# A change to a kernel

A Trainium2 kernel in raw Bass. Each change is traced through the code before it is run; then its result is given, and at the end why.

## The inputs

From the reference program:

~~~python
kernel_name = 'mk_flamingo_gated_d1_seqx_r2_8d81c7'
~~~

The reference program's inputs, by name, type and shape:

~~~text
x: float32 [8, 512, 512]
ctx_1024: float32 [8, 512, 512]
mask_BxS2_ik0: int32 [8, 512]
g_xattn: float32 [1]
g_ffn: float32 [1]
L0_xattn_gamma: float32 [512]
L0_xattn_ctx_gamma: float32 [512]
L0_xattn_Wq: float32 [512, 1024]
L0_xattn_Wkv: float32 [512, 128]
L0_xattn_Wout: float32 [1024, 512]
L0_xattn_Wff1: float32 [512, 4096]
L0_xattn_Wff2: float32 [2048, 512]
L0_ffn_slot_query: float32 [1, 16, 512]
L0_ffn_d_Wq: float32 [512, 512]
L0_ffn_d_Wk: float32 [512, 512]
L0_ffn_d_Wv: float32 [512, 512]
L0_ffn_d_Wo: float32 [512, 512]
L0_ffn_d_bq: float32 [512]
L0_ffn_d_bk: float32 [512]
L0_ffn_d_bv: float32 [512]
L0_ffn_d_bo: float32 [512]
L0_ffn_c_Wq: float32 [512, 512]
L0_ffn_c_Wk: float32 [512, 512]
L0_ffn_c_Wv: float32 [512, 512]
L0_ffn_c_Wo: float32 [512, 512]
L0_ffn_c_bq: float32 [512]
L0_ffn_c_bk: float32 [512]
L0_ffn_c_bv: float32 [512]
L0_ffn_c_bo: float32 [512]
L0_ffn_e_ln_g: float32 [16, 512]
L0_ffn_e_ln_b: float32 [16, 512]
L0_ffn_e_W1: float32 [16, 512, 2048]
L0_ffn_e_b1: float32 [16, 2048]
L0_ffn_e_Wg: float32 [16, 512, 2048]
L0_ffn_e_bg: float32 [16, 2048]
L0_ffn_e_W2: float32 [16, 2048, 512]
L0_ffn_e_b2: float32 [16, 512]
~~~

## The kernel

This version passes the check below. Parts that the changes do not touch are left out, as marked.

~~~python
import concourse.bass as bass
from concourse import mybir
from contextlib import ExitStack
F32 = mybir.dt.float32
F32R = mybir.dt.float32r
I32 = mybir.dt.int32
ALU = mybir.AluOpType
ACT = mybir.ActivationFunctionType
AX = mybir.AxisListType
P = 128
B, S, D = 8, 512, 512
KT = D // P
TT = S // P
H, DH = 16, 64
HP = H // 2
FF = 2048
NS, E = 16, 16
SH, SD = 16, 32
HS = SH * NS
EPS = 1e-5
MASKED = -1e30
def plain(ap):
    return ap.bitcast(F32)
def products(hi_lo_w, hi_lo_m):
    (w_hi, w_lo), (m_hi, m_lo) = hi_lo_w, hi_lo_m
    return ((w_hi, m_hi), (w_hi, m_lo), (w_lo, m_hi))
class Memory:
    def __init__(self, nc, stage, whole, taken=None):
        self.nc, self.stage, self.whole, self.taken = nc, stage, whole, taken
    def sbuf(self, name, shape, dtype=F32):
        return self.stage.enter_context(self.nc.sbuf_tensor(name, shape, dtype))
    def bank(self, name):
        return self.stage.enter_context(self.nc.psum_tensor(name, [P, 512], F32))
    def sem(self, name):
        if self.taken is None:
            return self.whole.enter_context(self.nc.semaphore(name))
# ... lines 37 to 53 left out
def load_piece(sp, place, xnT_d, pair, i, arrival):
    k, tok = i // TT, slice(i % TT * P, (i % TT + 1) * P)
    for part, t in enumerate(place):
        for j in range(2):
            sp.dma_start(plain(t[:, 2 * j:2 * j + 2, :]), xnT_d[part, 2 * pair + j, :, k::2, tok]).then_inc(arrival, 16)
def keep_piece(sp, place, t_d, pair, i, stored):
    k, tok = i // TT, slice(i % TT * P, (i % TT + 1) * P)
    for part, t in enumerate(reversed(place)):
        sp.dma_start(t_d[pair, :, :, part, k, tok].rearrange("w p s -> p w s"), plain(t[:, :, :])).then_inc(stored, 16)
# ... lines 63 to 84 left out
def several_blocks(nc, whole, taken, I, ident, gates, x1_d, x1_out_of_first, x1_stores):
    with ExitStack() as stage:
        mem = Memory(nc, stage, whole, taken)
# ... lines 88 to 109 left out
        prob, pT = mem.sbuf("all_prob", [P, S]), mem.sbuf("all_pT", [P, S])
# ... lines 111 to 148 left out
        def tensor(pe):
            begin(pe)
            pe.wait_ge(weights_in, 96)
            with pe.Fori(0, B) as b:
# ... lines 153 to 173 left out
                for n, (i, odd, t) in enumerate(turns):
# ... lines 175 to 184 left out
                    for j in range(TT):
                        last = nc.tensor.matmul(bank[2][:, 0:P], val[:, j, :, :].rearrange("p o v -> p (o v)"), pT[:, j * P:(j + 1) * P],
# ... lines 187 to 212 left out
        def vector(dve):
# ... lines 214 to 216 left out
            with dve.Fori(0, B) as b:
# ... lines 218 to 237 left out
                with dve.Fori(0, HP * TT) as block:
                    for odd in range(2):
# ... lines 240 to 250 left out
                        nc.vector.tensor_copy(pT[:, :], bank[1][:, :]).then_inc(dve_step, 1)
# ... lines 252 to 258 left out
def cross_attention(nc, whole, taken, I, ident, gates, many, first, x1_d, xnT_d, t_d, PIECES):
    x1_out = whole.enter_context(nc.semaphore("x1_out"))
    several_steps = several_blocks(nc, whole, taken, I, ident, gates, x1_d, x1_out, B * (TT * 16))
    with ExitStack() as stage:
        mem = Memory(nc, stage, whole, taken)
# ... lines 264 to 310 left out
        SC, MX, OB = (pair_bank(n) for n in ("att_scores", "att_maxima", "att_out"))
        G = [mem.bank(f"att_general{i}") for i in range(2)]
# ... lines 313 to 325 left out
        flat = lambda ap: ap.rearrange("o b j -> o (b j)")
# ... lines 327 to 337 left out
        g_ready, g_free = mem.sem("g_ready"), mem.sem("g_free")
# ... lines 339 to 347 left out
        order = [("x", 0, k) for k in range(KT)]
        order += [("q", 0, 0), ("q", 0, 1), ("q", 0, 2), ("c", 0, 0), ("q", 0, 3), ("kv", 0, 0)] + [("q", 0, i) for i in range(4, HP)]
        order += [("x", 1, k) for k in range(KT)] + [("c", 1, 0), ("kv", 1, 0)]
        for b in range(B - 1):
            order += [("q", b + 1, i) for i in range(HP)]
            if b + 2 < B:
                order += [("x", b + 2, k) for k in range(KT)] + [("c", b + 2, 0), ("kv", b + 2, 0)]
        use = {what: n for n, what in enumerate(order)}
        bank_of = lambda *what: (SC, MX)[what[2] // 2][:, what[2] % 2, :] if what[:2] == ("x", 0) else G[use[what] % 2]
# ... lines 357 to 363 left out
        with nc.Block() as block:
            @block.sync
            def _(sp):
# ... lines 367 to 371 left out
                def keep_xnT(b):
                    sp.wait_ge(g_free, turned("x", b, KT - 1))
                    for part, t in enumerate((nT_hi, nT_lo)):
                        sp.dma_start(xnT_d[part][b], plain(t[:, :, :])).then_inc(xnT_out, 16)
# ... lines 376 to 378 left out
                def following(b):
                    if b + 1 < B:
                        sp.wait_ge(g_ready, turned("x", b, KT - 1))
                        sp.dma_start(xin[:, :, :], x_v[b + 1]).then_inc(x_in, 16)
                    if b + 1 < B:
                        sp.wait_ge(g_ready, turned("c", b, 0))
# ... lines 385 to 409 left out
                for b in range(B):
# ... lines 411 to 425 left out
                    if b == late:
                        sp.wait_ge(many_ready, 1)
                        sp_many = sp.value_load(many[0:1, 0:1], min_val=0, max_val=1)
                        sp.wait_ge(g_ready, len(order))
# ... lines 430 to 441 left out
            def _(pe):
                def claim(*what):
                    if use[what] >= KT + 2:
                        pe.wait_ge(g_free, use[what] - 1)
                    return bank_of(*what)
                def turn_first():
                    for t in range(TT):
                        pe.wait_ge(x_normed, t + 1)
                        for k in range(KT):
                            last = nc.tensor.transpose(bank_of("x", 0, k)[:, t * P:(t + 1) * P], xin[:, t, k * P:(k + 1) * P], ident[:, :])
                            if t == TT - 1:
                                last.then_inc(g_ready, 1)
                def turn_x(b, k):
# ... lines 455 to 459 left out
                    last.then_inc(g_ready, 1)
                def turn_context(b):
# ... lines 462 to 465 left out
                    last.then_inc(g_ready, 1)
                def keys_values(b):
# ... lines 468 to 470 left out
                    pe.wait_ge(g_free, turned("c", b, 0))
                    n = 0
                    for k in range(KT):
                        for w, c in products((wkv_hi, wkv_lo), (cT_hi, cT_lo)):
# ... lines 475 to 477 left out
                    for k in range(KT):
                        for c, w in products((cT_hi, cT_lo), (wkv_hi, wkv_lo)):
                            last = nc.tensor.matmul(bank[:, P:P + DH], c[:, k, :], w[:, k, P:P + DH], start=n == 0, stop=n == 3 * KT - 1)
                            n += 1
                    last.then_inc(g_ready, 1)
                def queries(b, i):
                    bank = claim("q", b, i)
                    if i == 0 and b:
                        pe.wait_ge(g_free, turned("x", b, KT - 1))
                    n = 0
                    for k in range(KT):
                        if b == 0 and i == 0:
                            pe.wait_ge(g_free, turned("x", 0, k))
# ... lines 491 to 494 left out
                        for w, m in products((wq_hi, wq_lo), (nT_hi, nT_lo)):
                            last = nc.tensor.matmul(bank[:, :], w[:, k, i * P:(i + 1) * P], m[:, k, :], start=n == 0, stop=n == 3 * KT - 1)
                            n += 1
                    last.then_inc(g_ready, 1)
# ... lines 499 to 519 left out
                def pair_scores(b, i):
                    pe.wait_ge(g_free, turned("q", b, i))
# ... lines 522 to 527 left out
                    for n, (kk, q) in enumerate(products((k_hi[b % 2], k_lo[b % 2]), (q_hi, q_lo))):
# ... lines 529 to 534 left out
                def pair_out(b, i):
                    hi, lo = v_hi[b % 2], v_lo[b % 2]
# ... lines 537 to 540 left out
                    for odd in range(2):
                        nc.tensor.matmul(OB[:, odd, :], hi[:, cols[odd]], prob_hi[:, odd, :], start=True, stop=False)
                        nc.tensor.matmul(OB[:, odd, :], lo[:, cols[odd]], prob_hi[:, odd, :], start=False, stop=False)
                    pe.wait_ge(low_probs, b * HP + i + 1)
                    for odd in range(2):
                        last = nc.tensor.matmul(OB[:, odd, :], hi[:, cols[odd]], prob_lo[:, odd, :], start=False, stop=True)
                    last.then_inc(heads_out, 1)
                def output(b, i, tiles=range(TT)):
                    pe.wait_ge(o_done, b * HP + i + 1)
                    banks = out_banks(b)
                    for t in tiles:
                        if i == 0 and b > late:
                            pe.wait_ge(x_added, late * TT + t + 1)
                        if i == 0 and t == 0 and b == late:
                            pe.wait_ge(g_free, len(order))
# ... lines 556 to 559 left out
                        for n, (o, w) in enumerate(products((oT_hi, oT_lo), (wo_hi, wo_lo))):
# ... lines 561 to 575 left out
                nc.tensor.matmul(OB[:, 1, 0:B * TT], ones, flat(is_first), start=True, stop=True).then_inc(firsts_spread, 1)
# ... lines 577 to 637 left out
            def _(act):
                def high_x(b, k):
                    if k == 0 and b:
                        act.wait_ge(xnT_out, b * 32)
                    act.wait_ge(g_ready, turned("x", b, k))
                    nc.scalar.activation(nT_hi[:, k, :], bank_of("x", b, k)[:, :], ACT.Copy, scale=gam[:, 0, k:k + 1]).then_inc(x_hi_done, 1)
                def high_context(b):
                    act.wait_ge(g_ready, turned("c", b, 0))
                    nc.scalar.copy(two(cT_hi[:, :, :]), bank_of("c", b, 0)[:, :]).then_inc(c_hi_done, 1)
                def high_queries(b, i):
                    act.wait_ge(g_ready, turned("q", b, i))
                    nc.scalar.activation(q_hi[:, i, :], bank_of("q", b, i)[:, :], ACT.Copy, scale=q_scale).then_inc(q_hi_done, 1)
# ... lines 650 to 679 left out
                def high_wq(k):
                    act.wait_ge(wq_in[k], 16)
                    nc.scalar.copy(wq_hi[:, k, :], raw_wq[k]).then_inc(wq_hi_done, 1)
# ... lines 683 to 786 left out
            def _(dve):
# ... lines 788 to 818 left out
                def low_x(b, k):
                    dve.wait_ge(x_hi_done, b * KT + k + 1)
                    nc.vector.scalar_tensor_tensor(nT_lo[:, k, :], bank_of("x", b, k)[:, :], gam[:, 0, k:k + 1], plain(nT_hi[:, k, :]),
                                                   ALU.mult, ALU.subtract).then_inc(g_free, 1)
                def low_context(b):
                    dve.wait_ge(c_hi_done, b + 1)
                    nc.vector.tensor_tensor(two(cT_lo[:, :, :]), bank_of("c", b, 0)[:, :], two(plain(cT_hi[:, :, :])), ALU.subtract).then_inc(g_free, 1)
                def keys_values(b):
                    dve.wait_ge(g_ready, turned("kv", b, 0))
                    bank, par = bank_of("kv", b, 0), b % 2
# ... lines 829 to 834 left out
                    nc.vector.tensor_tensor(v_lo[par][:, mid], bank[:, P:P + DH], plain(v_hi[par][:, mid]), ALU.subtract).then_inc(g_free, 1)
# ... lines 836 to 845 left out
                def low_queries(b, i):
                    dve.wait_ge(q_hi_done, b * HP + i + 1)
                    nc.vector.scalar_tensor_tensor(q_lo[:, i, :], bank_of("q", b, i)[:, :], q_scale, plain(q_hi[:, i, :]),
                                                   ALU.mult, ALU.subtract).then_inc(g_free, 1)
# ... lines 850 to 886 left out
                nc.vector.tensor_scalar(flat(live_f), OB[0:1, 1, 0:B * TT], MASKED / 2, None, ALU.is_ge)
# ... lines 888 to 1008 left out
class FirstGroup:
    def __init__(self, nc, whole, plan, I, xnT_d):
        self.nc, self.I, self.xnT_d = nc, I, xnT_d
# ... lines 1012 to 1021 left out
    def places(self):
        HK = KT // 2 * P
        raw = [self.raw[:, 0, :], self.raw[:, 1, HK:], self.raw[:, 1, 0:HK]]
        parts = [[self.w1[:, part, 0:2, :].rearrange("p i n -> p (i n)"), self.w1[:, part, 6, :], self.a21[:, 0, part, :]] for part in range(2)]
        return list(zip(raw, *parts))
    def high_parts(self, act):
        act.wait_ge(self.raw_in, 32)
        for raw, hi, lo in self.places():
            self.nc.scalar.copy(hi, raw).then_inc(self.a_hi, 1)
    def low_parts(self, dve):
        for n, (raw, hi, lo) in enumerate(self.places()):
            dve.wait_ge(self.a_hi, n + 1)
            self.nc.vector.tensor_tensor(lo, raw, plain(hi), ALU.subtract).then_inc(self.first_lo, 1)
def feed_forward(nc, whole, taken, I, gates, early, turned_place, x_stats, load_slot, x1_begun, x1_d, xnT_d, t_d, made_pieces):
    with ExitStack() as stage:
        mem = Memory(nc, stage, whole)
# ... lines 1038 to 1067 left out
        w2_in, w2_kept = ([mem.sem(f"ff_w2_{n}{i}") for i in range(4)] for n in ("in", "kept"))
# ... lines 1069 to 1087 left out
        flat = lambda t: t.rearrange("p k s -> p (k s)")
# ... lines 1089 to 1092 left out
        def sync(sp, slot):
# ... lines 1094 to 1133 left out
            def load_w2_parts(n):
# ... lines 1135 to 1140 left out
                sp.dma_start(plain(w2[f % 4][:, :, :]), w2_d[f]).then_inc(w2_in[f % 4], 16)
# ... lines 1142 to 1222 left out
        def tensor(pe, slot):
            def multiply(bank, w, x, start, stop):
                c = 0
                for k in range(2):
                    for a, m in products([w[:, part, k * P:(k + 1) * P] for part in range(2)], [x[:, part, k, :] for part in range(2)]):
# ... lines 1228 to 1267 left out
            def down(g, tiles):
                n = 2 * g
                if tiles[0] == 0:
                    pe.wait_ge(u_lo, 2 * n + 4)
                    for j in range(2):
                        if n < FFQ:
                            pe.wait_ge(w2_lo, n + j + 1)
                        else:
                            pe.wait_ge(w2_in[(n + j) % 4], 16 * ((n + j - FFQ) // 4 + 1))
                for t in tiles:
# ... lines 1278 to 1281 left out
                    for j in range(2):
                        for a, w in products([u[(n + j) % 4][:, t // TT, part, rows] for part in range(2)], [w2[(n + j) % 4][:, part, :] for part in range(2)]):
# ... lines 1284 to 1315 left out
        def scalar(act, slot):
            def high_a(f):
# ... lines 1318 to 1321 left out
                raw, hi = raw_of(f), w1_of(f)
                nc.scalar.copy(hi[:, 0, 0:2, :].rearrange("p i n -> p (i n)"), raw[:, 0, :]).then_inc(a_hi, 1)
                nc.scalar.copy(hi[:, 0, 6, :], raw[:, 1, HK:]).then_inc(a_hi, 1)
                if f < PLAIN:
                    nc.scalar.copy(a21[:, f, 0, :], raw[:, 1, 0:HK]).then_inc(a_hi, 1)
            def high_s(f):
                act.wait_ge(s_made, step_of[f])
                nc.scalar.copy(w1_of(f)[:, 0, 2:6, :].rearrange("p i n -> p (i n)"), s_sums[:, :]).then_inc(s_hi, 1)
            def high_w2(f):
# ... lines 1331 to 1336 left out
                nc.scalar.copy(w2[f % 4][:, 0, :], raw2[f % 2][:, :]).then_inc(w2_hi, 1)
# ... lines 1338 to 1351 left out
            def high_u(n, i):
# ... lines 1353 to 1355 left out
                nc.scalar.copy(u[n % 4][:, i, 0, :], (first, second)[i][n % 2][:, :]).then_inc(u_hi, 1)
            def keep_p1(n):
                act.wait_ge(product[A11_B11], seven(n))
                act.wait_ge(u_made, 2 * (n - 2) + 2)
                nc.scalar.copy(gate0[n % 2][:, :], up_bank(n, A11_B11)[:, :]).then_inc(p1_kept, 1)
# ... lines 1361 to 1416 left out
        def gpsimd(pool):
# ... lines 1418 to 1430 left out
            def low_w1(f):
                raw, (hi, lo) = raw_of(f), [w1_of(f)[:, part] for part in range(2)]
                flat = lambda t: t.rearrange("p i n -> p (i n)")
                if f >= PLAIN:
                    pool.wait_ge(a_hi, a_hi_count(f))
                    tt(flat(lo[:, 0:2, :]), raw[:, 0, :], flat(plain(hi[:, 0:2, :])), ALU.subtract)
                    tt(lo[:, 6, :], raw[:, 1, HK:], plain(hi[:, 6, :]), ALU.subtract)
                nc.gpsimd.drain()
                pool.wait_ge(s_hi, step_of[f])
                tt(flat(lo[:, 2:6, :]), s_sums[:, :], flat(plain(hi[:, 2:6, :])), ALU.subtract).then_inc(w1_lo, 1)
# ... lines 1441 to 1468 left out
        def vector(dve, slot):
            v = nc.vector
            def first_lows(f):
                raw, lo = raw_of(f), w1_of(f)
                dve.wait_ge(a_hi, a_hi_count(f))
                v.tensor_tensor(lo[:, 1, 0:2, :].rearrange("p i n -> p (i n)"), raw[:, 0, :], plain(lo[:, 0, 0:2, :]).rearrange("p i n -> p (i n)"), ALU.subtract).then_inc(first_lo, 1)
                v.tensor_tensor(lo[:, 1, 6, :], raw[:, 1, HK:], plain(lo[:, 0, 6, :]), ALU.subtract).then_inc(first_lo, 1)
# ... lines 1476 to 1584 left out
def slot_places(nc, stack, low_bytes):
    sbuf = lambda name, shape: stack.enter_context(nc.sbuf_tensor(name, shape, F32))
    w = {n: sbuf(f"d_w{n}", [P, KT, D]) for n in "ovkq"}
    sbuf("to_slot_rows", [P, (low_bytes - 4 * (B * TT * 6 + 4 * KT * D)) // 4 + 2 * KT * HS + 2 * KT * D])
    xin = sbuf("y_xin", [P, TT, D])
    sbuf("to_slot_vectors", [P, 3 * KT * FF + 18 * 256 + 576])
# ... lines 1591 to 1603 left out
def slot_attention(nc, whole, I, ident, x_stats, slot_w, weights_in, wo_in, xin, x_in, vectors, small_in, ff, x1_stored, ff_down, low_bytes, o2T, hT, x1_d, yT_d):
    with ExitStack() as stage:
        mem = Memory(nc, stage, whole)
# ... lines 1607 to 1609 left out
            over = Memory(nc, after_prelude, whole)
            over.sbuf("values_out_weights_place", [P, 2, KT, D])
            over.sbuf("second_w1_first_part", [P, D])
            e_gain, e_shift, h_in, o1 = (over.sbuf(n, [P, D]) for n in ("e_gain", "e_shift", "h_in", "o1"))
            oT = over.sbuf("oT_s", [P, KT, P])
            b2 = over.sbuf("e_b2_rows", [E, D])
            bo_rows = over.sbuf("bo_rows", [P, D])
        with ExitStack() as plan:
            plan.enter_context(nc.sbuf_tensor("to_second_w1", [P, (low_bytes - 4 * KT * FF) // 4 - B * TT * 6], F32))
            second_w1 = plan.enter_context(nc.sbuf_tensor("e_w1_1", [P, KT, FF], F32))
        bias_rows = [second_w1[32 * n:32 * n + E, KT - 1, :] for n in range(2)]
        mem.sbuf("slot_weights_place", [P, 4, KT, D])
        every = mem.sbuf("every", [NS, P])
        mean, var, rstd, half = (mem.sbuf(f"y_{n}", [P, B * TT]) for n in ("mean", "var", "rstd", "half"))
        columns = mem.sbuf("slot_columns", [P, 32])
        shift, top, nb, total, mv, *inv = (columns[:, 2 * i:2 * i + 2] for i in (0, 1, 2, 3, 5, 4, 10))
# ... lines 1626 to 1632 stand in the diff
        A = [mem.sbuf(f"A_{part}", [P, KT, HS], F32R) for part in ("hi", "lo")]
        wkT = mem.sbuf("wkT", [P, KT, D])
        y = mem.sbuf("y", [P, TT, D])
        mem.sbuf("y_xin_place", [P, TT, D])
        with nc.sbuf_tensor("e_wg_0", [P, KT, FF], F32) as first_wg:
            pass
        yn = [mem.sbuf(f"yn_{part}", [P, 2, TT, D], F32R) for part in ("hi", "lo")]
# ... lines 1640 to 1646 stand in the diff
            pass
        zT = mem.sbuf("zT", [P, KT, SH, B, NS])
        with nc.sbuf_tensor("e_w2_1", [P, FF // P, D], F32) as second_w2:
            pass
        wq, wk, wv, wo = (slot_w[n] for n in "qkvo")
        sq, bk_col, bq_col = (vectors[n] for n in ("sq", "k_col", "q_col"))
        down_ready, down_taken, all_tiles = ff_down
        mem.sbuf("vectors_place", [P, 18 * 256 + 576 + D + 2 * 8])
        own_rows = mem.sbuf("own_rows", [P, CH])
        sqT = mem.sbuf("sqT", [P, KT, NS])
        qT = mem.sbuf("qT", [P, KT, NS])
        q_diag = mem.sbuf("q_diag", [P, KT, CH, NS])
        G = [mem.bank(f"slot_general{i}") for i in range(6)]
        SC = [mem.bank(f"slot_scores{i}") for i in range(2)]
        w1_in, wg_in, w2_in = ([mem.sem(f"e_{n}_in{i}") for i in range(2)] for n in ("w1", "wg", "w2"))
        gains_in, bias_in = mem.sem("d_gains_in"), mem.sem("e_bias_in")
        y_ready, yn_hi_done, yn_lo_done, *yT_out = (mem.sem(f"d_{n}") for n in ("y_ready", "yn_hi", "yn_lo", "yT_hi_out", "yT_lo_out"))
        g_ready, g_hi, g_free = (mem.sem(f"d_{n}") for n in ("g_ready", "g_hi", "g_free"))
        scored, nb_ready, exps = (mem.sem(f"d_{n}") for n in ("scored", "nb_ready", "exps"))
        built, copied, kept = (mem.sem(f"d_{n}") for n in ("built_by_pe", "copied_by_act", "kept_by_dve"))
        BUILT = {what: n + 1 for n, what in enumerate(
            ["slot_queries_turned", *(f"w_turned{c}" for c in range(KT)), "q", *(f"A{g}" for g in range(CH)), "shift", "slots_out", "o", "o2_turned", "h_turned"])}
        COPIED = {what: n + 1 for n, what in enumerate(["first_rstd", *(f"wkT{c}" for c in range(KT)), *(f"A_hi{g}" for g in range(CH)), "other_rstd", "last_rstd"])}
        KEPT = {what: n + 1 for n, what in enumerate(
            ["first_variances", "sqT", "qT", "q_diag", *(f"A_lo{g}" for g in range(CH)), "shift", "other_variances", "oT", "o1", "last_variance", "h_in"])}
        order = [("y", 0, k) for k in range(KT)]
        for b in range(B):
# ... lines 1674 to 1681 stand in the diff
        bank_of = lambda *what: G[bank_at(use[what])]
        done = lambda *what: use[what] + 1
        splits = [what for what in order if what[0] in "yp"]
        split_done = {what: n + 1 for n, what in enumerate(splits)}
        heads = lambda t, g: t.rearrange("p k (c g s) -> p g k c s", c=KT, g=CH)[:, g]
        small = lambda bank: bank[:, 0:KT * KT * NS].rearrange("p (k c s) -> p k c s", k=KT, c=KT)
        flat = lambda t, i: t[:, 2 * i:2 * i + 2, :].rearrange("p t n -> p (t n)")
        EARLY = 2 * TT
        def load_rows(sp, b):
            sp.dma_start(xin[:, :, :], x_v[b]).then_inc(x_in, 16)
        def second_rows(sp):
            sp.wait_ge(y_ready, 1)
            load_rows(sp, 1)
        def sync(sp):
            def keep(b):
                sp.wait_ge(g_hi, split_done["y", b, KT - 1])
                sp.dma_start(yT_d[0][b], plain(yT[0][:, :, :])).then_inc(yT_out[0], 16)
                sp.wait_ge(g_free, done("y", b, KT - 1))
                sp.dma_start(yT_d[1][b], plain(yT[1][:, :, :])).then_inc(yT_out[1], 16)
            x_out, all_stores = x1_stored
            keep(0)
            sp.dma_start(bv_col[:, :], I["L0_ffn_d_bv"].rearrange("(k p) -> p k", p=P), allow_slow_non_contiguous=True).then_inc(gains_in, 16)
            for i in range(2):
                sp.wait_ge(x_out[i], all_stores)
            for b in range(B):
                if b + 2 < B:
                    sp.wait_ge(y_ready, b + 2)
                    load_rows(sp, b + 2)
                if b == B - 2:
                    sp.wait_ge(y_ready, B)
                    load_w1_part(sp, first_w1, I["L0_ffn_e_W1"][0], 3, w1_in[0])
                if b + 1 < B:
# ... lines 1714 to 1719 stand in the diff
                    sp.dma_start(b2[:, :], I["L0_ffn_e_b2"]).then_inc(gains_in, 16)
                    sp.dma_start(bo_rows[:, :], I["L0_ffn_d_bo"].unsqueeze(0).to_broadcast([P, D])).then_inc(gains_in, 16)
                if b == 2:
                    for to, name in ((o1, "slot_query"), (e_gain, "e_ln_g"), (e_shift, "e_ln_b")):
                        rows = I[f"L0_ffn_{name}"]
                        rows = rows if name == "slot_query" else rows.unsqueeze(0)
                        sp.dma_start(to[:, :], rows.to_broadcast([B, NS, D])).then_inc(gains_in, 16)
            sp.wait_ge(scored, B * 2)
            load_w1_part(sp, first_w1, I["L0_ffn_e_W1"][0], 0, w1_in[0])
            for part in range(2):
                sp.wait_ge(yT_out[part], B * 16)
                load_w2_part(sp, first_w2, I["L0_ffn_e_W2"][0], part, w2_in[0])
            sp.wait_ge(yn_lo_done, B)
            load_w1_part(sp, first_w1, I["L0_ffn_e_W1"][0], 2, w1_in[0])
            sp.wait_ge(g_ready, done("z", B - 2, 1))
            for k in (0, 2):
                load_w1_part(sp, first_wg, I["L0_ffn_e_Wg"][0], k, wg_in[0])
            for n, rows in enumerate(bias_rows):
                sp.dma_start(rows, I["L0_ffn_e_" + ("b1", "bg")[n]]).then_inc(bias_in, 16)
# ... lines 1739 to 1745 stand in the diff
            load_w1(sp, second_wg, I["L0_ffn_e_Wg"][1], wg_in[1])
            load_w1_part(sp, second_w1, I["L0_ffn_e_W1"][1], 0, w1_in[1])
        def claim(pe, *what):
            n = use[what]
            if n >= len(G):
                pe.wait_ge(g_free, n - len(G) + 1)
            elif bank_at(n) < CH:
                pe.wait_ge(kept, KEPT[f"A_lo{bank_at(n)}"])
            else:
                pe.wait_ge(kept, KEPT["shift"])
            return bank_of(*what)
        def turn_rows(pe, b):
            pe.wait_ge(y_ready, b + 1)
            for k in range(KT):
                bank = claim(pe, "y", b, k)
                for t in range(TT):
                    last = nc.tensor.transpose(bank[:, t * P:(t + 1) * P], y[:, t, k * P:(k + 1) * P], ident[:, :])
                last.then_inc(g_ready, 1)
# ... lines 1764 to 1797 left out
        def tensor(pe):
            def score(b):
                pe.wait_ge(g_free, done("y", b, KT - 1))
# ... lines 1801 to 1804 left out
                for i in range(2):
                    n = 0
                    for k in range(KT):
                        for a, m in products([t[:, k, i * P:(i + 1) * P] for t in A], [t[:, k, :] for t in yT]):
                            last = nc.tensor.matmul(SC[i][:, :], a, m, start=n == 0, stop=n == 3 * KT - 1)
                            n += 1
                    last.then_inc(scored, 1)
            def turn_probs(b):
                pe.wait_ge(exps, (b + 1) * 2)
                for j in range(2):
                    bank = claim(pe, "p", b, j)
                    for t in range(2):
                        for i in range(2):
                            tok = (2 * j + t) * P
                            last = nc.tensor.transpose(bank[:, t * HS + i * P:t * HS + (i + 1) * P], prob[:, i, tok:tok + P], ident[:, :])
                    last.then_inc(g_ready, 1)
            def sums(b, i):
                pe.wait_ge(g_free, done("p", b, 1))
                pe.wait_ge(yn_lo_done, b + 1)
# ... lines 1824 to 1830 stand in the diff
            def turn_sums(b):
                pe.wait_ge(g_free, done("z", b, 1))
                for j in range(2):
                    bank = claim(pe, "zt", b, j)
                    for k in range(2):
                        for i in range(2):
                            d = (2 * j + k) * P
                            last = nc.tensor.transpose(bank[:, k * HS + i * P:k * HS + (i + 1) * P], z[:, i, d:d + P], ident[:, :])
                    last.then_inc(g_ready, 1)
            for b in range(B):
                score(b)
                if b >= 2:
                    turn_sums(b - 2)
                if b >= 1:
# ... lines 1845 to 1853 stand in the diff
            turn_sums(B - 1)
            pe.wait_ge(g_free, len(order))
            pe.wait_ge(wo_in, 32)
            for c in range(KT):
                for k in range(KT):
                    for g in range(CH):
                        h = c * CH + g
                        last = nc.tensor.matmul(G[0][g * SD:(g + 1) * SD, c * P:(c + 1) * P], wv[:, k, h * SD:(h + 1) * SD],
                                                zT[:, k, h, :, :].rearrange("p b s -> p (b s)"), start=k == 0, stop=k == KT - 1)
            last.then_inc(built, 1)
            pe.wait_ge(kept, KEPT["oT"])
            for k in range(KT):
                last = nc.tensor.matmul(G[2][:, :], oT[:, k, :], wo[:, k, :], start=k == 0, stop=k == KT - 1)
            last.then_inc(built, 1)
            pe.wait_ge(gains_in, 6 * 16)
            pe.wait_ge(kept, KEPT["o1"])
# ... lines 1870 to 1877 left out
        def first_copies(act):
# ... lines 1879 to 1883 left out
            for c in range(KT):
                act.wait_ge(built, BUILT[f"w_turned{c}"])
                nc.scalar.copy(wkT[:, c, :], G[c][:, :]).then_inc(copied, 1)
            for g in range(CH):
                act.wait_ge(built, BUILT[f"A{g}"])
                nc.scalar.copy(heads(A[0], g), small(G[g])).then_inc(copied, 1)
            values(act, 0)
            row_copies(act, 0)
        def values(act, b):
            act.wait_ge(y_ready, b + 1)
            if b >= 2:
                act.wait_ge(g_ready, done("z", b - 2, 1))
            nc.scalar.copy(yn[0][:, b % 2], y[:, :, :]).then_inc(yn_hi_done, 1)
        def row_copies(act, b):
            if b:
                act.wait_ge(yT_out[0], b * 16)
                act.wait_ge(scored, b * 2)
            for k in range(KT):
                act.wait_ge(g_ready, done("y", b, k))
                nc.scalar.copy(yT[0][:, k, :], bank_of("y", b, k)[:, :]).then_inc(g_hi, 1)
        def scalar(act):
# ... lines 1905 to 1911 stand in the diff
                    nc.scalar.activation(prob[:, i, :], SC[i][:, :], ACT.Exp, bias=nb[:, i:i + 1], accum_out=total[:, i:i + 1]).then_inc(exps, 1)
            act.wait_ge(kept, KEPT["other_variances"])
            nc.scalar.activation(rstd[:, EARLY:], var[:, EARLY:], ACT.Ln)
            act.drain()
            nc.scalar.activation(rstd[:, EARLY:], rstd[:, EARLY:], ACT.Exp, scale=-0.5).then_inc(copied, 1)
            for b in range(B):
                if b:
                    values(act, b)
                exp(b)
                if b + 1 < B:
                    row_copies(act, b + 1)
                probs(b)
            act.wait_ge(kept, KEPT["last_variance"])
            nc.scalar.activation(last_rstd, sd, ACT.Ln)
            act.drain()
            nc.scalar.activation(last_rstd, last_rstd, ACT.Exp, scale=-0.5).then_inc(copied, 1)
            act.wait_ge(built, BUILT["o2_turned"])
            nc.scalar.copy(o2T[:, :, :].rearrange("p k n -> p (k n)"), G[1][:, :])
        def gpsimd(pool):
            for b in range(B):
                pool.wait_ge(yn_hi_done, b + 1)
                nc.gpsimd.tensor_tensor(yn[1][:, b % 2], y[:, :, :], plain(yn[0][:, b % 2]), ALU.subtract).then_inc(yn_lo_done, 1)
            pool.wait_ge(gains_in, 6 * 16)
            nc.gpsimd.tensor_tensor(o1[:, :], o1[:, :], bo_rows[:, :], ALU.add).then_inc(yn_lo_done, 1)
        def statistics(first, last):
            part = slice(first, last)
            rows_mean_var(nc, x_stats[:, part, :], mean[:, part], var[:, part], half[:, part])
            nc.vector.tensor_scalar(var[:, part], var[:, part], EPS, None, ALU.add).then_inc(kept, 1)
# ... lines 1940 to 1956 left out
        def row_lows(dve, b):
            if b:
                dve.wait_ge(yT_out[1], b * 16)
            for k in range(KT):
                dve.wait_ge(g_hi, split_done["y", b, k])
                nc.vector.tensor_tensor(yT[1][:, k, :], bank_of("y", b, k)[:, :], plain(yT[0][:, k, :]), ALU.subtract).then_inc(g_free, 1)
# ... lines 1963 to 1973 left out
            nc.vector.drain()
            nc.vector.tensor_tensor(q_diag[:, :, :, :], qT[:, :, :].unsqueeze(2).to_broadcast([P, KT, CH, NS]),
                                    own_rows[:, :].unsqueeze(1).unsqueeze(3).to_broadcast([P, KT, CH, NS]), ALU.mult).then_inc(kept, 1)
            dve.wait_ge(copied, COPIED["first_rstd"])
            refine(rstd[:, 0:EARLY], var[:, 0:EARLY], half[:, 0:EARLY])
            norm(dve, 0)
        def keep_products(dve):
            for g in range(CH):
                dve.wait_ge(copied, COPIED[f"A_hi{g}"])
                nc.vector.tensor_tensor(heads(A[1], g), small(G[g]), plain(heads(A[0], g)), ALU.subtract).then_inc(kept, 1)
            dve.wait_ge(built, BUILT["shift"])
            nc.vector.tensor_copy(shift, G[4][:, 0:2]).then_inc(kept, 1)
        def keep_first_rows(dve):
            row_lows(dve, 0)
        def vector(dve):
# ... lines 1989 to 1995 stand in the diff
                    nc.vector.tensor_reduce(top[:, i:i + 1], SC[i][:, :], AX.X, ALU.max)
                nc.vector.drain()
                nc.vector.tensor_tensor(top, top, shift, ALU.add)
                nc.vector.drain()
                nc.vector.tensor_tensor(nb, shift, top, ALU.subtract).then_inc(nb_ready, 1)
            def inverse(b):
                dve.wait_ge(exps, (b + 1) * 2)
                nc.vector.reciprocal(inv[b % 2], total)
                nc.vector.drain()
            def sums(b, i):
                dve.wait_ge(g_ready, done("z", b, i))
                nc.vector.tensor_scalar(z[:, i, :], bank_of("z", b, i)[:, :], inv[b % 2][:, i:i + 1], None, ALU.mult).then_inc(g_free, 1)
            def turned_sums(b):
                for j in range(2):
                    dve.wait_ge(g_ready, done("zt", b, j))
                    nc.vector.tensor_copy(zT[:, 2 * j:2 * j + 2, :, b, :], bank_of("zt", b, j)[:, :].rearrange("p (k h s) -> p k h s", k=2, h=SH)).then_inc(g_free, 1)
            statistics(EARLY, B * TT)
            norm(dve, 1)
            for b in range(B):
                maxima(b)
                if b == 0:
                    dve.wait_ge(copied, COPIED["other_rstd"])
                    refine(rstd[:, EARLY:], var[:, EARLY:], half[:, EARLY:])
                if 1 <= b < B - 1:
                    norm(dve, b + 1)
                if b >= 2:
                    turned_sums(b - 2)
                if b >= 1:
# ... lines 2024 to 2032 stand in the diff
                sums(B - 1, i)
            turned_sums(B - 1)
            dve.wait_ge(gains_in, 6 * 16)
            dve.wait_ge(built, BUILT["slots_out"])
            nc.vector.tensor_tensor(oT[:, :, :], G[0][:, :].rearrange("p (k n) -> p k n", k=KT),
                                    bv_col.unsqueeze(2).to_broadcast([P, KT, P]), ALU.add).then_inc(kept, 1)
            dve.wait_ge(yn_lo_done, B + 1)
            dve.wait_ge(built, BUILT["o"])
            nc.vector.tensor_tensor(o1[:, :], G[2][:, :], o1[:, :], ALU.add).then_inc(kept, 1)
            nc.vector.drain()
            nc.vector.bn_stats(stat1, o1[:, :])
            nc.vector.drain()
            nc.vector.bn_aggr(mv, stat1)
            nc.vector.drain()
            nc.vector.tensor_scalar(sd, mv[:, 1:2], EPS, None, ALU.add).then_inc(kept, 1)
# ... lines 2048 to 2078 left out
        return (first_w1, first_wg, first_w2, second_w2, second_w1, second_wg), w1_in, wg_in, w2_in, bias_rows, bias_in
# ... lines 2080 to 2086 left out
def load_w2_part(queue, w2, src, q, arrival):
    J = FF // 4 // P
    queue.dma_start(w2[:, q * J:(q + 1) * J, :].rearrange("p j n -> p (j n)"),
                    src[q * J * P:(q + 1) * J * P, :].rearrange("(p j) n -> p (j n)", p=P)).then_inc(arrival, 16)
def expert_low_bytes():
    FT = FF // P
    return 4 * (2 * FT * E + KT * 32 + 2 * FF // 4 + FT * 32 + D + B + KT * FF) + 224
def experts(nc, whole, I, ident, hT, o2T, early_w, w1_in, wg_in, w2_in, bias_rows, bias_in):
    with ExitStack() as stage:
        mem = Memory(nc, stage, whole)
        FT = FF // P
        Q, QW = 4, 32
        C = FF // Q
# ... lines 2100 to 2112 left out
        mem.sbuf("w1_1_place", [P, KT, FF])
        with nc.sbuf_tensor("c_lent", [P, 4, KT, D], F32) as lent:
            pass
        mem.sbuf("w1_0_place", [P, KT, FF])
        with nc.sbuf_tensor("c_wo", [P, KT, D], F32) as c_wo:
            pass
        mem.sbuf("wg_w2_0_place", [P, 2, KT, FF])
        mem.sbuf("wg_1_place", [P, KT, FF])
        mem.sbuf("w2_1_place", [P, KT, FF])
# ... lines 2122 to 2128 left out
        h_ready, u_ready, g_ready, u_taken, g_taken, turned, pre_ready, silu_ready, ug_ready = (
            mem.sem(f"e_{n}") for n in ("h_ready", "u_ready", "g_ready", "u_taken", "g_taken", "turned", "pre_ready",
# ... lines 2131 to 2150 left out
        with nc.Block() as block:
            @block.sync
            def _(sp):
# ... lines 2154 to 2157 left out
                with sp.Fori(1, E // 2) as turn:
                    for i in range(2):
# ... lines 2160 to 2162 left out
                        sp.wait_ge(g_ready, turn * 2 + (i - 1))
                        load_w1(sp, wg[i], of(I["L0_ffn_e_Wg"], e), wg_in[i])
                sp.wait_ge(g_ready, E - 1)
# ... lines 2166 to 2182 left out
            def _(pe):
                def grow(e, i, between=None):
                    pe.wait_ge(h_ready, e + 1)
                    for bank, w, arrival, value, taken, ready in ((UP[0], w1[i], w1_in[i], in_parts(e, i), u_taken, u_ready),
                                                                  (UP[1], wg[i], wg_in[i], arrived(e, i) + 48 * (1 - i), g_taken, g_ready)):
# ... lines 2188 to 2202 left out
                def shrink(e, i):
                    pe.wait_ge(ug_ready, e + 1)
                    pe.wait_ge(w2_in[i], in_parts(e, i))
# ... lines 2206 to 2251 left out
            def _(act):
                def start(e, i):
                    act.wait_ge(u_ready, e + 1)
                    act.wait_ge(ug_ready, e)
                    nc.scalar.copy(rows[0][:, :], UP[0][:, :]).then_inc(u_taken, 1)
                def finish(e, i):
                    act.wait_ge(down_ready, e + 1)
                    act.wait_ge(folded, e)
                    nc.scalar.copy(y_parts[:, :], YB[:, :]).then_inc(parts_taken, 1)
# ... lines 2261 to 2263 left out
                def both(e, i):
                    start(e + 1, 1 - i)
                    finish(e, i)
                    if isinstance(e, int) and e == E - 3:
                        for q in range(Q):
                            load_w2_part(act, w2[i], I["L0_ffn_e_W2"][e + 2], q, last_w2_in[q])
                    elif not (isinstance(e, int) and e == E - 2):
                        load_w2(act, w2[i], of(I["L0_ffn_e_W2"], e + 2), w2_in[i])
# ... lines 2272 to 2283 left out
            def _(dve):
# ... lines 2285 to 2287 left out
                def start(e, i):
                    dve.wait_ge(g_ready, e + 1)
# ... lines 2290 to 2333 left out
def token_attention(nc, whole, I, ident, gates, low_bytes, early_weights, o2T, bo_place, x1_d, yT_d, out):
    lent, wo, wqT, bias, wk_in, wv_in, wo_in, c_small_in = early_weights
    wk, wv = (lent[:, i, :, :] for i in (1, 2))
    with ExitStack() as stage:
        mem = Memory(nc, stage, whole)
        HT = HS // P
# ... lines 2340 to 2342 left out
        PB = TT // 2
        HALF = P // 2
        bias_k = mem.sbuf("bias_k", [P, B, HS])
# ... lines 2346 to 2348 left out
        used = 4 * (B * HS + 4 * PB * SH + 2 * KT * P)
        mem.sbuf("c_filler", [P, (low_bytes - 4 * KT * FF - used) // 4])
        pT = [mem.sbuf(f"c_pT_{part}", [P, PB, 2, HT, P], F32R) for part in ("hi", "lo")]
        with nc.sbuf_tensor("c_last_pT", [P, 2, PB, 2, HT, P], F32R) as last_pT:
            pass
        yT = [[mem.sbuf(f"c_yT_{part}0", [P, KT, S], F32R) for part in ("hi", "lo")]]
        with nc.sbuf_tensor("raw_values", [P, TT, D], F32) as raw:
# ... lines 2356 to 2362 left out
        WK = [mem.sbuf(f"WK_{part}", [P, KT, B, HS], F32R) for part in ("hi", "lo")]
        VW = [mem.sbuf("VW_hi", [P, B, HT, D], F32R), VW_lo]
        yT.append([mem.sbuf(f"c_yT_{part}1", [P, KT, S], F32R) for part in ("hi", "lo")])
        prob = [mem.sbuf(f"c_prob{i}", [P, PB, 2, HS]) for i in range(2)]
# ... lines 2367 to 2372 left out
        SC = [mem.bank(f"c_scores{i}") for i in range(PB)]
# ... lines 2374 to 2405 left out
        values_of = lambda b: [last_pT[:, n] for n in range(2)] if b == B - 1 else [p[:, :, :, :, :] for p in pT]
# ... lines 2407 to 2409 left out
        with nc.Block() as block:
            @block.sync
            def _(sp):
                def load_y(b):
                    for part in range(2):
                        sp.dma_start(plain(yT[b % 2][part][:, :, :]), yT_d[part][b]).then_inc(yT_in[b % 2], 16)
# ... lines 2416 to 2445 left out
            def _(pe):
# ... lines 2447 to 2471 left out
                def scores(b):
                    pe.wait_ge(yT_in[b % 2], arrived(b, 32))
                    for j in range(PB):
                        if b:
                            pe.wait_ge(sc_taken, (b - 1) * PB + j + 1)
                        for t in range(2):
                            n = 0
                            tok = (2 * j + t) * P
                            for k in range(KT):
                                for a, w in products([y[:, k, tok:tok + P] for y in yT[b % 2]], [w[:, k, b, :] for w in WK]):
                                    last = nc.tensor.matmul(SC[j][:, t * HS:(t + 1) * HS], a, w, start=n == 0, stop=n == 3 * KT - 1)
# ... lines 2483 to 2500 left out
                def sums(b):
# ... lines 2502 to 2506 left out
                    for t in range(TT):
# ... lines 2508 to 2510 left out
                        for r in range(HT):
                            for a, w in products([p[:, j, t % 2, r, :] for p in values_of(b)], [w[:, b, r, :] for w in VW]):
# ... lines 2513 to 2559 left out
            def _(act):
# ... lines 2561 to 2564 left out
                def split(b):
# ... lines 2566 to 2569 left out
                    for j in range(PB):
                        act.wait_ge(turned, b * PB + j + 1)
                        nc.scalar.copy(values_of(b)[0][:, j].rearrange("p t r n -> p (t r n)"), turned_bank(b, j)[:, :]).then_inc(p_hi, 1)
                def values(b):
                    for t in range(HT):
                        act.wait_ge(w_ready, made("vw", b, t))
                        nc.scalar.copy(vw_place(b, t)[0], of_bank("vw", b, t)[:, :]).then_inc(w_hi, 1)
                    if b >= TT:
                        act.wait_ge(w_lo_pool, b - TT + 1)
                    nc.scalar.copy(raw[:, b % TT, :], of_bank("vw", b, 1)[:, :]).then_inc(w_raw, 1)
                nc.scalar.preload_act_table_set("exp_and_others")
                for g in range(2, CH):
                    act.wait_ge(w_ready, made("bk", g))
                    nc.scalar.copy(to_heads(bias_k[:, :, :], g), of_heads(of_bank("bk", g))).then_inc(copied, 1)
                for k in range(KT):
                    for g in range(CH):
                        act.wait_ge(w_ready, made("wk", k, g))
                        nc.scalar.copy(wk_place(k, g)[0], of_heads(of_bank("wk", k, g))).then_inc(w_hi, 1)
                act.wait_ge(c_small_in, 96)
                act.wait_ge(w_ready, made("v"))
                nc.scalar.copy(bo_rows, bo).then_inc(w_hi, 1)
# ... lines 2591 to 2603 left out
            def _(pool):
# ... lines 2605 to 2609 left out
                for b in range(B):
# ... lines 2611 to 2613 left out
                    hi, lo = vw_place(b, 1)
                    nc.gpsimd.tensor_tensor(lo, raw[:, b % TT, :], plain(hi), ALU.subtract).then_inc(w_lo_pool, 1)
            @block.vector
            def _(dve):
                by_head = lambda j, i: prob[i][:, j, :, :].rearrange("p t (h s) -> p (t h) s", s=NS)
                per_slot = lambda a: a.unsqueeze(2).to_broadcast([P, 2 * SH, NS])
                def shift(b):
                    if b >= 2:
                        dve.wait_ge(turned, (b - 1) * PB)
                    for j in range(PB):
                        dve.wait_ge(scored, b * PB + j + 1)
                        nc.vector.tensor_tensor(prob[b % 2][:, j, :, :], SC[j][:, :].rearrange("p (t n) -> p t n", t=2),
                                                bias_k[:, b:b + 1, :].to_broadcast([P, 2, HS]), ALU.add).then_inc(sc_taken, 1)
# ... lines 2627 to 2638 left out
                def low_parts(b):
                    for j in range(PB):
                        dve.wait_ge(p_hi, b * PB + j + 1)
                        flat = [p[:, j].rearrange("p t r n -> p (t r n)") for p in values_of(b)]
                        nc.vector.tensor_tensor(flat[1], turned_bank(b, j)[:, :], plain(flat[0]), ALU.subtract).then_inc(p_lo, 1)
# ... lines 2644 to 2648 left out
                def keys_low(k, g):
                    hi, lo = wk_place(k, g)
                    dve.wait_ge(w_hi, hi_done["wk", k, g])
                    nc.vector.tensor_tensor(lo, of_heads(of_bank("wk", k, g)), plain(hi), ALU.subtract).then_inc(w_free, 1)
                def values_low(b):
                    hi, lo = vw_place(b, 0)
# ... lines 2655 to 2657 left out
                    nc.vector.tensor_tensor(lo, of_bank("vw", b, 0)[:, :], plain(hi), ALU.subtract).then_inc(w_free, 1)
# ... lines 2659 to 2699 left out
def gated_block(nc, I, out):
# ... lines 2701 to 2705 left out
    with ExitStack() as whole:
        sbuf = lambda stack, name, shape: stack.enter_context(nc.sbuf_tensor(name, shape, F32))
# ... lines 2708 to 2727 left out
        with ExitStack() as until_experts:
            hT = sbuf(until_experts, "hT", [P, KT, E, B])
            with ExitStack() as until_slots:
                x_stats = sbuf(until_slots, "x_stats", [P, B * TT, 6])
                slot_w_in, slot_wo_in, slot_x_in, slot_small_in = (whole.enter_context(nc.semaphore(f"slot_{n}_in")) for n in ("weights", "wo", "x", "small"))
# ... lines 2733 to 2742 left out
                early_w, w1_in, wg_in, w2_in, bias_rows, bias_in = slot_attention(nc, whole, I, ident, x_stats, slot_w, slot_w_in, slot_wo_in, slot_x, slot_x_in, slot_vectors, slot_small_in,
                                                              ff, x1_stored, ff_down, expert_low_bytes(), o2T, hT, x1_d, xnT_d)
            early_weights = experts(nc, whole, I, ident, hT, o2T, early_w, w1_in, wg_in, w2_in, bias_rows, bias_in)
# ... lines 2746 to 2755 left out
    arrays, I = {}, {}
# ... lines 2757 to 2759 left out
        I[name] = nc.dram_tensor(f"in_{name}", a.shape, mybir.dt.from_np(a.dtype), kind="ExternalInput").ap()
# ... lines 2761 to 2763 left out
~~~

## The check

Each version is built for the chip and then run in the instruction-level simulator with its race detector on. The run must end, and the outputs must be finite and agree with the reference within bounds. A version can fail by a data race, a semaphore race, a deadlock, NaN or inf, wrong values, a read of memory that it has not written, or a refusal by the build. The simulator fills memory that was never written with NaN and refuses most reads of bytes that still belong to an earlier tile.

## Change 1, to the kernel above

~~~diff
--- before.py
+++ after.py
@@ -1626,7 +1626,7 @@
         last_rstd, spare_col = columns[:, 22:23], columns[:, 30:31]
         sd, bv_col, stat1 = columns[:, 12:13], columns[:, 16:16 + KT], columns[:, 24:30]
         used = 4 * (B * TT * 6 + 4 * KT * D + P + 4 * B * TT + 32)
-        second_pT = [mem.sbuf(f"pT_{part}_even", [P, TT, HS], F32R) for part in ("hi", "lo")]
+        pT = [mem.sbuf(f"pT_{part}", [P, TT, HS], F32R) for part in ("hi", "lo")]
         mem.sbuf("slot_filler", [P, (low_bytes - used) // 4 - 2 * TT * HS])
         with nc.sbuf_tensor("e_w1_0", [P, KT, FF], F32) as first_w1:
             pass
@@ -1640,7 +1640,7 @@
         with nc.sbuf_tensor("e_w2_0", [P, FF // P, D], F32) as first_w2:
             pass
         yT = [mem.sbuf(f"yT_{part}", [P, KT, S], F32R) for part in ("hi", "lo")]
-        pT = [second_pT, [mem.sbuf(f"pT_{part}_odd", [P, TT, HS], F32R) for part in ("hi", "lo")]]
+        mem.sbuf("first_w2_third_part", [P, FF // P // 4, D])
         prob = mem.sbuf("d_prob", [P, 2, S])
         z = mem.sbuf("z", [P, 2, D])
         with nc.sbuf_tensor("e_wg_1", [P, KT, FF], F32) as second_wg:
@@ -1674,8 +1674,8 @@
             order += [("zt", b - 2, i) for i in range(2)] if b >= 2 else []
             order += [("z", b - 1, 0)] if b >= 1 else []
             order += [("y", b + 1, k) for k in range(KT)] if b + 1 < B else []
+            order += [("z", b - 1, 1)] if b >= 1 else []
             order += [("p", b, i) for i in range(2)]
-            order += [("z", b - 1, 1)] if b >= 1 else []
         order += [("zt", B - 2, i) for i in range(2)] + [("z", B - 1, i) for i in range(2)] + [("zt", B - 1, i) for i in range(2)]
         use = {what: n for n, what in enumerate(order)}
         bank_at = lambda n: n % len(G)
@@ -1714,6 +1714,8 @@
                     keep(b + 1)
                 if b < 4:
                     load_w2_part(sp, second_w2, I["L0_ffn_e_W2"][1], b, w2_in[1])
+                if b == 4:
+                    load_w2_part(sp, first_w2, I["L0_ffn_e_W2"][0], 2, w2_in[0])
                 if b == 1:
                     sp.wait_ge(built, BUILT[f"A{CH - 1}"])
                     load_w1_part(sp, first_w1, I["L0_ffn_e_W1"][0], 1, w1_in[0])
@@ -1739,7 +1741,6 @@
             sp.wait_ge(g_ready, done("z", B - 1, 1))
             for k in (1, 3):
                 load_w1_part(sp, first_wg, I["L0_ffn_e_Wg"][0], k, wg_in[0])
-            load_w2_part(sp, first_w2, I["L0_ffn_e_W2"][0], 2, w2_in[0])
             sp.wait_ge(g_ready, len(order))
             load_w2_part(sp, first_w2, I["L0_ffn_e_W2"][0], 3, w2_in[0])
             sp.wait_ge(built, BUILT["slots_out"])
@@ -1824,7 +1825,7 @@
                 bank = claim(pe, "z", b, i)
                 n = 0
                 for t in range(TT):
-                    for a, m in products([x[:, t, i * P:(i + 1) * P] for x in pT[b % 2]], [x[:, b % 2] for x in yn]):
+                    for a, m in products([x[:, t, i * P:(i + 1) * P] for x in pT], [x[:, b % 2] for x in yn]):
                         last = nc.tensor.matmul(bank[:, :], a, m[:, t, :], start=n == 0, stop=n == 3 * TT - 1)
                         n += 1
                 last.then_inc(g_ready, 1)
@@ -1845,9 +1846,9 @@
                     sums(b - 1, 0)
                 if b + 1 < B:
                     turn_rows(pe, b + 1)
-                turn_probs(b)
                 if b >= 1:
                     sums(b - 1, 1)
+                turn_probs(b)
             turn_sums(B - 2)
             for i in range(2):
                 sums(B - 1, i)
@@ -1905,7 +1906,7 @@
             def probs(b):
                 for i in range(2):
                     act.wait_ge(g_ready, done("p", b, i))
-                    nc.scalar.copy(flat(pT[b % 2][0], i), bank_of("p", b, i)[:, :]).then_inc(g_hi, 1)
+                    nc.scalar.copy(flat(pT[0], i), bank_of("p", b, i)[:, :]).then_inc(g_hi, 1)
             def exp(b):
                 act.wait_ge(nb_ready, b + 1)
                 for i in range(2):
@@ -1989,7 +1990,7 @@
             def prob_lows(b):
                 for i in range(2):
                     dve.wait_ge(g_hi, split_done["p", b, i])
-                    nc.vector.tensor_tensor(flat(pT[b % 2][1], i), bank_of("p", b, i)[:, :], plain(flat(pT[b % 2][0], i)), ALU.subtract).then_inc(g_free, 1)
+                    nc.vector.tensor_tensor(flat(pT[1], i), bank_of("p", b, i)[:, :], plain(flat(pT[0], i)), ALU.subtract).then_inc(g_free, 1)
             def maxima(b):
                 for i in range(2):
                     dve.wait_ge(scored, b * 2 + i + 1)
@@ -2024,9 +2025,9 @@
                     sums(b - 1, 0)
                 if b + 1 < B:
                     row_lows(dve, b + 1)
-                prob_lows(b)
                 if b >= 1:
                     sums(b - 1, 1)
+                prob_lows(b)
                 inverse(b)
             turned_sums(B - 2)
             for i in range(2):
~~~

### Trace

1. Hunks in order.
 - a: the even pair `second_pT` becomes the only pair, `pT`, in the same place.
 - b: the odd pair after `yT` becomes an unnamed reservation, `first_w2_third_part`.
 - c: in `order`, `("z", b - 1, 1)` moves ahead of the two `p` entries. This renumbers waits on `g_ready` and `g_free` and shifts the banks `G[n % 6]`.
 - d: sync loads part 2 of `first_w2` at b == 4, incrementing `w2_in[0]`.
 - e: the late load of that part is removed.
 - f: PE `sums` reads the single `pT`.
 - g: PE runs `sums(b - 1, 1)` before `turn_probs(b)`.
 - h: ACT `probs` writes `pT[0]`.
 - i: DVE `prob_lows` writes `pT[1]`.
 - j: DVE runs `sums(b - 1, 1)` before `prob_lows(b)`.

2. Space (a, b). One `pT` part is TT*HS = 4*256 = 1024 floats, so a pair is 2048 floats or 8192 bytes per partition. The reservation is FF//P//4 * D = 4*512 = 2048 floats, also 8192 bytes. `slot_filler` still subtracts 2*TT*HS, the size of the one pair ahead of it. Every later address is unchanged, so total space is too.

3. Does the reservation coincide with part 2 of `first_w2`? `e_w2_0` starts where `yT` starts. The two `yT` parts take 2*KT*S = 4096 floats. `load_w2_part` with q = 2 writes `w2[:, 8:12, :]`, floats 4096 to 6143 of the row. The reservation spans exactly those; `prob` begins at 6144 and `z` at 7168, which together form part 3. The early load touches neither `yT` nor `prob`.

4. Is anything else alive in those bytes at b = 4? No printed line of this stage names them after hunk b: `pT[...]` with a parity index is gone from all three users (f, h, i). For the preceding stage, the old code had ACT write this place at b = 1, and the DMA goes out at b = 4. Before it, sync has passed `x_out[i]` at `all_stores` and, through `keep(5)`, both `g_hi` for y(5,3) and `g_free` for y(5,3). Those increments come late in the ACT and DVE queues, behind PE's transposes of rows 5. The feed-forward's own layout lines are left out; what is printed gives no remaining user.

5. Single buffer, ACT side. Can `probs(b)` overwrite `pT[0]` while PE still reads it for `sums(b - 1, 1)`? ACT does `act.wait_ge(g_ready, done("p", b, i))` first. PE issues `sums(b - 1, 0)`, `turn_rows(b + 1)`, `sums(b - 1, 1)`, `turn_probs(b)`. The Trainium skill's TensorE page says matmuls start and complete in program order, and each increment sits on the last matmul of its group. For b = 1, with `order` indices: y(0) 0–3, y(1) 4–7, p(0) 8–9, z(0,0) 10, y(2) 11–14, z(0,1) 15, p(1) 16–17. ACT waits for 17, reached only after z(0,1) has raised the count to 16. That write is safe for both halves i, since z(0,0) is earlier still.

6. DVE side: `prob_lows(b)` writes `pT[1]` after `g_hi` reaches `split_done["p", b, i]`, raised by the ACT copy that itself waited as in step 5. So the low part also follows the last read by `sums(b - 1, 1)`. The next read, `sums(b, 0)`, waits for `g_free` at `done("p", b, 1)`, the DVE's increment for the second half; both parts are complete by then.

7. Do increments match the new numbering? For a middle b:
 - `order`: zt0, zt1, z0, y0–y3, z1, p0, p1.
 - PE: `turn_sums(b-2)`, `sums(b-1,0)`, `turn_rows(b+1)`, `sums(b-1,1)`, `turn_probs(b)`. Same.
 - DVE: `turned_sums(b-2)`, `sums(b-1,0)`, `row_lows(b+1)`, `sums(b-1,1)`, `prob_lows(b)`. Same.

 For b = 7 the y group vanishes in all three. The tail zt(6), z(7,0), z(7,1), zt(7) is the same in each. `splits` filters y and p only; their relative order is untouched, and ACT's `row_copies(b+1)` then `probs(b)` follows it.

8. Deadlock over banks? `claim` waits for `g_free` at n - 5 when n >= 6. At b = 1: z(0,1) = 15 needs 10, meaning p(0,1) freed, which DVE did in its trip 0. p(1,0) = 16 needs 11, z(0,0) freed; p(1,1) = 17 needs 12, y(2,0) freed. That last needs `row_lows(2)`, fed by ACT `row_copies(2)`, which follows `exp(1)` and needs `keep(1)` and `scored` 4. None depends on p(1). In a middle trip, z1 needs zt1, p0 needs z0, p1 needs y0: all earlier in DVE order. At b = 7 the sequence is zt0 zt1 z0 z1 p0 p1 after the previous z1 p0 p1; p1 at n needs n-6, the p1 of trip 6. No cycle appears.

9. Could the moved `sums(b-1,1)` wait on something later? PE waits there for p(b-1,1) freed and `yn_lo_done` b, both already met by `sums(b-1,0)`. DVE's copy waits for z(b-1,1) on `g_ready`, and PE reaches it without `exps` of b. `turn_probs(b)` then waits for `exps` (b+1)*2, whose chain is `maxima(b)` at the head of the DVE trip. It is already issued.

10. Correction to step 8's last trip: step 7 has nine entries between; trip 7's p1 is the sixth of its own trip, so n-6 is indeed p(6,1), freed by `prob_lows(6)` before DVE trip 7. The conclusion stands.

11. `inv`, `z`, `yn`, `prob`. `sums(b-1,1)` reads `inv[(b-1)%2]`, written and drained by `inverse(b-1)` a trip earlier; `inverse(b)` writes the other slot. `z[:, 1, :]` is overwritten after `turned_sums(b-2)` has waited for zt(b-2,1), so PE has read the old z. `values(b)` waits for z(b-2,1), now raised earlier within PE trip b-1; the name carries the new number. `exp(b)` overwrites `prob` after `probs(b-1)` has waited for both transposes of b-1.

12. PSUM sharing: a y or p bank is read by ACT, then by DVE after `g_hi`, and PE reclaims it after `g_free`. The z and zt banks have DVE as sole reader. Shifted bank numbers keep the n-6 rule. The first six claims are all y entries, so the `kept` branches are unchanged.

13. `w2_in[0]` (d, e). Four parts, 64 in total, before and after. The printed consumer is `pe.wait_ge(w2_in[i], in_parts(e, i))`; `in_parts` itself is left out, but one wait precedes `shrink` and nothing printed waits on an intermediate count. Part 2 landing before parts 0 and 1 therefore changes no total. Waits removed with the late load: none, since `done("z", B-1, 1)` stays for the `first_wg` parts.

14. Weighing: no fault was met. The riskiest new access is ACT's overwrite of the sole `pT[0]`, closed by `act.wait_ge(g_ready, done("p", b, i))` together with `sums(b - 1, 1)` standing ahead of `turn_probs(b)` on PE. Second is the early DMA into the third part, closed by the exact 8192-byte fit. The forecast is that the version passes, with left-out lines as the residual risk.

Verdict before the run: it passes the check (chance of passing: 91 in 100).

### Result

The version failed with a data race.

~~~text
RaceCondition: Single-core race (core 0)
WRITE(e_w1_1) without proper synchronization with prior op WRITE(pT_hi) which is Activation instruction #921, but this WRITE is only synchronized with Activation instructions through #918. The current op is SDMA packets on HWDGE queue of SP (qSPDynamicHW) engines 0,1,2,3,4,5,6,7,8,9,10,11,12,13,14,15 (#579 on engine 0).
Prior Instruction I-17498 : ACT TensorCopy wait:S[d_g_ready]>=73 out=[dt.float32r@pT_hi_set:[[1024, 128], [1, 512]]] in=[dt.float32@slot_general0_set:[[512, 128], [1, 512]]]  update:S[d_g_hi]++1
Current Instruction I-9870 :  SP DMACopy out=[dt.float32@e_w1_1_set+6144:[[8192, 16], [1, 2048]]] in=[dt.float32@in_L0_ffn_e_b1_set:[[2048, 16], [1, 2048]]] queue=qSPDynamicHW mode=Copy oob_is_err=True cce_op=AluOpType.bypass single_packet=False ant_dge_precooked=True  update:S[e_bias_in]+=16
~~~

## Trying a fix

The SP copy of `b1` into `e_w1_1+6144` is unordered with ACT #921, a write of `pT_hi`. Its wait for `d_g_ready` at 73 is `done("p", 7, 0)`, so it is `probs(7)`, i = 0. `bias_rows` lie in part 3 of `second_w1`, over the bytes that both `pT` parts use. SP loads them after `done("z", B - 2, 1)`. Formerly batch 6 was the even pair's last user. Hunk a makes batch 7 use this pair too, and hunk c lowers that wait from 74 to 72. The repair needs a wait for the last read, by `sums(7, 1)`: `done("z", B - 1, 1)`, 78, already next in SP's queue. Moving it ahead of the loop covers both rows and parts; `first_wg` parts 0 and 2 replace only the even `yn` halves and may stay.

~~~diff
--- before.py
+++ after.py
@@ -1737,7 +1737,7 @@
             for k in (0, 2):
                 load_w1_part(sp, first_wg, I["L0_ffn_e_Wg"][0], k, wg_in[0])
+            sp.wait_ge(g_ready, done("z", B - 1, 1))
             for n, rows in enumerate(bias_rows):
                 sp.dma_start(rows, I["L0_ffn_e_" + ("b1", "bg")[n]]).then_inc(bias_in, 16)
-            sp.wait_ge(g_ready, done("z", B - 1, 1))
             for k in (1, 3):
                 load_w1_part(sp, first_wg, I["L0_ffn_e_Wg"][0], k, wg_in[0])
~~~

Count 78 follows all matmuls that read `pT`, and those follow the ACT and DVE writes through `g_hi` and `g_free`, so both bias rows land on dead bytes. `bias_in` still receives 32, and no address changes. The bias loads now depend on `z(7, 1)`; no printed line ahead of it waits for `bias_in`. A second fault after the reported point, in the expert stage's left-out lines, is the remaining risk, and it is small. Chance of passing: 93 in 100.

The patched version passed the check.

The run confirms the order that the move supplies: with `done("z", B - 1, 1)` ahead of the loop the race is gone and the outputs agree (not run on a chip). The patch cures the fault and keeps every hunk of the change. It gives up the overlap of the bias loads with the work from z(6,1) to z(7,1). That `first_wg` parts 0 and 2 cover "only the even `yn` halves" rests on `load_w1_part`, which is left out.

## Why change 1 failed

Two writes of the same bytes need an order between them; the message reports a breach of that rule, and the Trainium skill's architecture page says engines synchronise only through semaphores. Before the change, b = 7 used the odd pair, so the wait for z(6,1) was enough for the rows. By the printed sizes they cover, on their 32 partitions, all but the first 224 floats of the `pT` pair. A chip could lose bias rows or probabilities too (not run).

The trace in hindsight. Step 4 asked who else lives in a place only for the vacated odd pair. No step asked it of the retained pair, whose lifetime grew by one trip. Step 14 called the overwrite of `pT[0]` closed on the strength of PE's reads alone, as if `pT` had no other tenant. Step 13 noted that the `done("z", B-1, 1)` wait stays, yet not that the bias loop stood ahead of it.

The printed `plan` block and `bias_rows` give the alias by addition, and the numbering in step 5 can be carried to b = 7.

Step 10 corrected nothing: its result, p(6,1), is right, but step 8 had already named it.

To carry over. When two alternating buffers are merged into one, list every later tenant of the retained buffer's bytes, overlays included, and check that each tenant's wait covers the last trip that now uses it.
